# A change to a kernel

A Trainium2 kernel in raw Bass. Each change is traced through the code before it is run; then its result is given, and at the end why.

## The inputs

The reference program's inputs, by name, type and shape:

~~~text
x: float32 [32, 64, 512]
ctx_4096: float32 [32, 64, 512]
g_xattn: float32 [2]
g_ffn: float32 [2]
L0_xattn_Wq: float32 [64, 64]
L0_xattn_bq: float32 [64]
L0_xattn_Wk: float32 [64, 64]
L0_xattn_bk: float32 [64]
L0_xattn_Wv: float32 [64, 64]
L0_xattn_bv: float32 [64]
L0_xattn_Wo: float32 [64, 64]
L0_xattn_bo: float32 [64]
L0_ffn_gate_w: float32 [16, 512]
L0_ffn_w_gate_up: float32 [16, 256, 512]
L0_ffn_w_down: float32 [16, 512, 128]
L0_ffn_shared_w_gate_up: float32 [1024, 512]
L0_ffn_shared_w_down: float32 [512, 512]
L1_xattn_Wq: float32 [64, 64]
L1_xattn_bq: float32 [64]
L1_xattn_Wk: float32 [64, 64]
L1_xattn_bk: float32 [64]
L1_xattn_Wv: float32 [64, 64]
L1_xattn_bv: float32 [64]
L1_xattn_Wo: float32 [64, 64]
L1_xattn_bo: float32 [64]
L1_ffn_qweight: int32 [8, 512, 16]
L1_ffn_lut4: float32 [512, 16]
L1_ffn_lut8: float32 [512, 256]
L1_ffn_bias: float32 [512]
~~~

## The kernel

This version passes the check below. Parts that the changes do not touch are left out, as marked.

~~~python
from contextlib import ExitStack
import concourse.bass as bass
from concourse import mybir
P = 128
B, C, T = 32, 64, 512
TILES = B * C // P
TC = T // P
HEADS0, WINDOW = 8, 16
HD = C // HEADS0
GROUPS = 2 * HEADS0
LEFT = WINDOW // 2
PADDED = T + WINDOW - 1
HEADS1 = 8
LH = T // HEADS1
EXPERTS, EI, SI = 16, 128, 512
SLOT_TILES = 48
# ... lines 17 to 20 left out
WL_BANKS = 0, 1, 6, 7
# ... lines 22 to 25 left out
ACT = mybir.ActivationFunctionType
AX = mybir.AxisListType
# ... lines 28 to 40 stand in the diff
def later(i, first=1):
    return not (isinstance(i, int) and i < first)
def follows(i, n):
    return not (isinstance(i, int) and i + n >= TILES)
def build(nc, a):
    ctx = ExitStack()
    with ctx:
# ... lines 48 to 51 left out
        X = sb("X", [P, TILES, T])
        w_att = sb("w_att", [P, 8, P])
        bias_att = sb("bias_att", [P, 8])
        ident = sb("ident", [P, P])
        gates = sb("gates", [P, 4])
        gbias = sb("gbias", [P, 2])
# ... lines 58 to 63 left out
        ctx_t = sb("ctx_t", [P, T])
        xn = sb("xn", [P, T])
        xo = sb("xo", [P, T])
# ... lines 67 to 75 left out
        ps = ctx.enter_context(nc.psum_tensor("ps", [P, 8, 512], F32))
        used = {}
        def carve(area, key, n):
            at = used.get(key, 0)
# ... lines 80 to 82 left out
        w_shared = sb("w_shared", [P, TC * 2 * SI + 4 * T])
        w_sgu = w_shared[:, 0:TC * 2 * SI].rearrange("p (k n) -> p k n", k=TC)
        w_sdn = w_shared[:, TC * 2 * SI:].rearrange("p (k n) -> p k n", k=4)
        w1 = lambda n: carve(work, 1, n)
        late = w_exp[:, EXPERTS - LATE_EXPERTS:, :].rearrange("p e n -> p (e n)")
        w1l = lambda n: carve(late, "1l", n)
# ... lines 89 to 103 stand in the diff
        ssum = w1(CT)
        srec = w1(CT)
        lg = w1(EXPERTS)
# ... lines 107 to 118 stand in the diff
        chosen = w2(TILES * EXPERTS).rearrange("p (i e) -> p i e", e=EXPERTS)
        prod = w2(TILES * 2 * EXPERTS).rearrange("p (i k e) -> p i k e", k=2, e=EXPERTS)
        pos = w2(TILES * 2)
        base = w2(TILES * 2)
# ... lines 123 to 132 left out
        first = w2(EXPERTS)
# ... lines 134 to 178 left out
        bqk = w3(2 * P).rearrange("p (a o) -> p a o", a=2)
        bias_ffn = w3(T)
# ... lines 181 to 199 stand in the diff
                experts_known picked_ready added
                y_col wl_turned wlT_ready const3_loaded gated_bias bias_added y1_gathered y2_gathered q3_done k3_done xn_ready
# ... lines 202 to 204 left out
        for u in range(UNROLL):
            for name in "gathered turned xT_ready gu_done th2_done act2_ready act2_turned act2T_ready dn_done ysb_ready y_stored col_ready".split():
                S[f"{name}{u}"] = sem(f"{name}{u}")
        s = type("Sems", (), S)
        def S_(name):
# ... lines 210 to 231 stand in the diff
        @block.sync
        def _(sp):
            def load(dst, src, sm=s.small_loaded):
                sp.dma_start(dst, src).then_inc(sm, 16)
            load(X[:, 0, :], x_rows[0:P, :], s.x_loaded)
            load(ctx_t[:, :], c_rows[0:P, :], s.ctx_loaded)
            sp.wait_ge(s.zeroed, 1)
# ... lines 239 to 265 stand in the diff
                sp.dma_start(w_exp[:, bass.ds(e, 1), TC * 2 * EI:], a["w_dn"][bass.ds(e * P, P), :]).then_inc(done, 16)
# ... lines 267 to 296 stand in the diff
            for h in range(2):
                rows = slice(h * C, (h + 1) * C)
                load(w_att[rows, 4:8, rows], a["w_att1"], s.layer1_loaded)
            turn(0, before=False)
            with sp.Fori(1, EXPERTS - LATE_EXPERTS) as i:
                turn(i)
            with sp.Fori(EXPERTS - LATE_EXPERTS, TILES - 2) as i:
# ... lines 304 to 314 stand in the diff
                load_expert(e, s.late_loaded)
            with sp.Fori(0, TURNS) as it:
                for u in range(UNROLL):
                    sp.wait_ge(S_(f"ysb_ready{u}"), it + 1)
                    sp.dma_start(y_rows[:, bass.ds(UNROLL * it + u, 1), :], ysb[u]).then_inc(S_(f"y_stored{u}"), 16)
# ... lines 320 to 343 left out
        def _(pool):
            pool.memset(w_att[:, :, :], 0.0).then_inc(s.zeroed, 1)
            pool.memset(consts[:, 0:1], -0.5).then_inc(s.iota_done, 1)
            pool.memset(k_pad, 0.0).then_inc(s.iota_done, 1)
            pool.memset(v_pad, 0.0).then_inc(s.iota_done, 1)
            pool.iota(iota16, pattern=[[1, EXPERTS]], base=0, channel_multiplier=0,
                      allow_small_or_imprecise_dtypes=True).then_inc(s.iota_done, 1)
            pool.memset(ident[:, :], 0.0).then_inc(s.ident_done, 1)
# ... lines 352 to 357 stand in the diff
                pool.tensor_scalar(veps[:, :], mv[:, 1:2], EPS, None, ALU.add).then_inc(s.veps_ready, 1)
                pool.wait_ge(s.veps_ready, 1)
                pool.sem_clear(s.veps_ready)
                pool.tensor_tensor(rstd[:, :], veps[:, :], consts[:, 0:1], ALU.pow).then_inc(s.rstd_ready, 1)
            def add_ffn(i):
# ... lines 363 to 382 stand in the diff
                      allow_small_or_imprecise_dtypes=True).then_inc(s.tri_ready, 1)
            pool.iota(slot_no, pattern=[[1, SLOT_TILES]], base=0, channel_multiplier=0,
                      allow_small_or_imprecise_dtypes=True).then_inc(s.tri_ready, 1)
            pool.iota(row_no, pattern=[[1, P]], base=0, channel_multiplier=0,
                      allow_small_or_imprecise_dtypes=True).then_inc(s.tri_ready, 1)
            pool.iota(codes, pattern=[[1, CODES]], base=0, channel_multiplier=0,
                      allow_small_or_imprecise_dtypes=True).then_inc(s.tri_ready, 1)
            pool.memset(low_bits.bitcast(mybir.dt.uint8), 1).then_inc(s.tri_ready, 1)
            pool.wait_ge(s.tri_ready, 7)
# ... lines 392 to 398 stand in the diff
            pool.wait_ge(s.x2_stored, 16 * TILES)
            for c in POOL_CHOICES:
                pool.tensor_scalar(to_tile[:, c, :], slot_no, base[:, c:c + 1], token[:, c // 2:c // 2 + 1],
                                   ALU.is_equal, ALU.mult).then_inc(s.p_to_tile_ready, 1)
# ... lines 403 to 459 left out
        def _(act_e):
            sc = act_e
            sc.dma_start(gates[:, 0:4], a["gate4"].partition_broadcast(P)).then_inc(s.small_loaded, 16)
            for h in range(2):
                sc.dma_start(bias_att[h * C:(h + 1) * C, :], a["b_att"]).then_inc(s.small_loaded, 16)
# ... lines 465 to 487 stand in the diff
            def gate_ffn(i):
# ... lines 489 to 529 stand in the diff
            def copy_xT(it, u):
                sc.wait_ge(S_(f"turned{u}"), it + 1)
                sc.activation(xT[u], ps[:, u % 2, :], ACT.Copy).then_inc(S_(f"xT_ready{u}"), 1)
# ... lines 533 to 559 left out
            def copy_v(i):
                sc.wait_ge(s.v_done, i + 1)
                sc.activation(vv[0], ps[:, 4, :], ACT.Identity, bias=bias_att[:, 6:7]).then_inc(s.v3_copied, 1)
                for h in range(2):
                    rows, other = slice(h * C, (h + 1) * C), slice((1 - h) * C, (2 - h) * C)
                    sc.activation(vv[1][other], ps[rows, 4, :], ACT.Identity,
                                  bias=bias_att[rows, 6:7]).then_inc(s.v3_copied, 1)
# ... lines 567 to 569 left out
            def turn3(i):
# ... lines 571 to 580 left out
                sc.activation(xo[:, :], ps[:, 6, :], ACT.Identity, bias=gbias[:, 1:2],
                              scale=gates[:, 1:2]).then_inc(s.xo3_ready, 1)
# ... lines 583 to 595 left out
        def _(dve):
# ... lines 597 to 605 left out
            def root_in():
                dve.wait_ge(s.rstd_ready, 1)
                dve.sem_clear(s.rstd_ready)
            def normalise(src, out, done):
                dve.tensor_scalar(out, src, mv[:, 0:1], rstd[:, :], ALU.subtract, ALU.mult).then_inc(done, 1)
            def row_tile(i):
                return X[:, bass.ds(i, 1), :].squeeze(1)
            sv = ps[:, 0:2, :].rearrange("p b (w t) -> p (b w) t", t=CT)
# ... lines 614 to 646 stand in the diff
            def sum_exps(i):
                dve.wait_ge(s.exp_done, i + 1)
                dve.tensor_reduce(ssum, dv.rearrange("p w t -> p t w"), AX.X, ALU.add).then_inc(s.a_link, 1)
# ... lines 650 to 691 stand in the diff
                normalise(row_tile(i), x2, s.b_normed)
# ... lines 693 to 695 left out
                part_statistics(row_tile(i))
# ... lines 697 to 707 stand in the diff
                dve.max(top, lg).then_inc(s.top_ready, 1)
            def top_experts(i):
                dve.wait_ge(s.top_ready, 1)
                dve.sem_clear(s.top_ready)
                dve.max_index(topi, top, lg).then_inc(s.r_link, 1)
                dve.tensor_tensor(margin[:, bass.ds(i, 1)], top[:, 1:2], top[:, 0:1], ALU.subtract).then_inc(s.r_link, 1)
            def expert_numbers(i):
                dve.wait_ge(s.r_link, R_LINKS * i + 2)
                dve.tensor_copy(topf, topi[:, 0:2]).then_inc(s.r_link, 1)
            def mark_experts(i):
                dve.wait_ge(s.r_link, R_LINKS * i + 3)
                for k in range(2):
                    dve.tensor_scalar(onehot[:, bass.ds(i, 1), k, :].squeeze(1), iota16, topf[:, k:k + 1], None,
# ... lines 721 to 744 stand in the diff
            dve.wait_ge(s.gates_done, 1)
            for n in range(2):
                dve.tensor_tensor(gbias[:, n:n + 1], bias_att[:, 4 * n + 3:4 * n + 4], gates[:, n:n + 1],
                                  ALU.mult).then_inc(s.gbias_done, 1)
            turn(0, before=False)
# ... lines 750 to 757 stand in the diff
            def link(ins):
                links[0] += 1
                ins.then_inc(s.c_link, 1)
                dve.wait_ge(s.c_link, links[0])
            dve.wait_ge(s.r_link, R_LINKS * TILES)
            dve.wait_ge(s.routed, TILES)
# ... lines 764 to 772 left out
            for n, d in enumerate((1, 2, 4, 8)):
                dst = scan[(n + 1) % 2]
# ... lines 775 to 785 left out
            for n, d in enumerate((1, 2, 4, 8)):
                dst = cum[n % 2]
# ... lines 788 to 807 left out
            half = 24
# ... lines 809 to 938 left out
        def _(pe):
            def mm(out, lhsT, rhs, start=True, stop=True, **kw):
                return pe.matmul(out, lhsT, rhs, start=start, stop=stop, **kw)
            def turn4(out, src, done):
# ... lines 943 to 1053 stand in the diff
                if c in POOL_CHOICES:
                    pe.wait_ge(s.p_to_tile_ready, by_pool)
                else:
                    pe.wait_ge(s.d_to_tile_ready, c + 1 - by_pool)
                ins = mm(ps[:, 1, 0:SLOT_TILES], to_row[:, c, :], to_tile[:, c, :], c == 0, c == 2 * TILES - 1)
            ins.then_inc(s.ids_summed, 1)
# ... lines 1060 to 1079 left out
            def expert_turn(it):
# ... lines 1081 to 1088 left out
                for u in range(UNROLL):
                    e = expert_of(it, u)
                    pe.wait_ge(S_(f"xT_ready{u}"), it + 1)
                    for k in range(TC):
                        ins = mm(ps[:, 2 + u, 0:2 * EI], xT[u][:, k * P:(k + 1) * P],
# ... lines 1094 to 1101 left out
            def q3(i):
                pe.wait_ge(s.xn_ready, i + 1)
                for j in range(TC):
                    ins = mm(ps[:, 2, j * P:(j + 1) * P], xn[:, j * P:(j + 1) * P], w_att[:, 4, :])
                ins.then_inc(s.q3_done, 1)
            def k3(i):
                pe.wait_ge(s.ctx_loaded, 16 * (TILES + 1 + i))
                for j in range(TC):
                    ins = mm(ps[:, 3, j * P:(j + 1) * P], ctx_t[:, j * P:(j + 1) * P], w_att[:, 5, :])
# ... lines 1111 to 1115 left out
            def scores(i):
                pe.wait_ge(s.qk3_ready, 2)
                pe.sem_clear(s.qk3_ready)
                for f in range(2):
                    rows = slice(f * LH, (f + 1) * LH)
                    for b in range(2):
                        for j in range(TC):
                            at = slice(j * P + b * C, j * P + (b + 1) * C)
                            ins = mm(ps[b * C:(b + 1) * C, f, j * C:(j + 1) * C], qT[rows, at], kT[rows, at])
                ins.then_inc(s.s3_done, 1)
# ... lines 1126 to 1202 left out
    def by_rows(w, chunks):
        return w.T.reshape(chunks, P, w.shape[0]).transpose(1, 0, 2)
# ... lines 1205 to 1228 left out
~~~

## The check

Each version is built for the chip and then run in the instruction-level simulator with its race detector on. The run must end, and the outputs must be finite and agree with the reference within bounds. A version can fail by a data race, a semaphore race, a deadlock, NaN or inf, wrong values, a read of memory that it has not written, or a refusal by the build. The simulator fills memory that was never written with NaN and refuses most reads of bytes that still belong to an earlier tile. The race detector takes semaphore waits and drains, with what follows from them, as order. Queue order serves between TensorE's matmuls and transposes, except in the row-tile case below; on another engine it does not order a compute instruction's write after an earlier compute instruction's read, whatever the distance. It also counts as data races, when nothing orders them, two engines on one PSUM bank and 32-partition quadrant, reads included; two matmuls from different row tiles of one tiling mode into one bank and quadrant; and two Pool instructions in which different Q7 cores both read or both write the same 16 partitions, the cores being counted from each operand's start partition. A wait on an engine's compute instruction covers its earlier compute instructions. Most reads of SBUF or PSUM bytes last written under another tensor's name are refused, padding included.

## Change 1, to the kernel above

~~~diff
--- before.py
+++ after.py
@@ -28,13 +28,12 @@
 F32, F16, I32, U32 = mybir.dt.float32, mybir.dt.float16, mybir.dt.int32, mybir.dt.uint32
 CT = 64
 CHUNKS = T // CT
-HALO = CT + WINDOW - 1
-PAIRS = WINDOW // 2
-QK_DVE = tuple(range(PAIRS))
-AV_DVE = tuple(range(PAIRS))
-N_DVE = len(QK_DVE) + len(AV_DVE)
-SD = 5
-NZ = 3
+ROUNDS = 8
+QK_STEPS = ((0, 0, 2, 0), (0, 2, 2, 2), (1, 0, 4, 4), (2, 0, 4, 8), (0, 0, 4, 12))
+QK_OF_GROUP = 2, 3, 4, 5
+AV_SLOTS = (1, 0), (1, 1), (2, 0), (2, 1), (0, 0), (0, 1), (1, 0), (1, 1)
+GW = 4
+SLOT = GW * T
 A_LINKS = 3
 R_LINKS = 4
 LATE_EXPERTS = 5
@@ -89,15 +88,14 @@
         q = w1(T)
         k_pad = w1(PADDED + 1)
         v_pad = w1(PADDED + 1)
-        q2 = w1(HD * CT)
-        k2 = w1(HD * HALO)
-        v2 = w1(HD * HALO)
         diff = w1(WINDOW * CT)
+        heads = w1(2 * P).rearrange("p (f g j) -> p f g j", f=2, g=4)
+        spread = w1(2 * P).rearrange("p (f c) -> p f c", f=2)
         attended = used[1]
         x2 = w1(T)
         x2T = w1(T)
         th = w1(T)
-        act = th
+        actT = w1(T)
         w_router = w1(TC * EXPERTS).rearrange("p (k e) -> p k e", k=TC)
         iota16 = w1(EXPERTS)
         smax = w1(CT)
@@ -107,12 +105,9 @@
         top = w1(8)
         topi = w1(8).bitcast(U32)
         topf = w1(2)
-        actT = x2T
-        o2 = w1(T)
-        oT = w1(T)
+        xo2 = w1(T)
         xffn = w1(T)
-        zd = [w1l(2 * HD * CT) for _ in range(NZ)]
-        sd = [w1l(HD * CT) for _ in range(SD)]
+        zr = [w1l(SLOT) for _ in range(3)]
         w2 = lambda n: carve(work, 2, n)
         tri = w2(P)
         ones = w2(P)
@@ -181,19 +176,16 @@
         x2_rows = nc.dram_tensor("x2_rows", [B * C, T], F32, kind="Internal").ap()
         y_slots = nc.dram_tensor("y_slots", [SLOTS, T], F32, kind="Internal").ap()
         y_rows = y_slots.rearrange("(r s) d -> r s d", s=SLOT_TILES)
-        q_dram = nc.dram_tensor("q_dram", [TILES, CHUNKS, P, CT], F32, kind="Internal").ap()
-        kv_dram = [nc.dram_tensor(f"{n}_dram", [TILES, CHUNKS, P, HALO], F32, kind="Internal").ap() for n in "kv"]
-        o_dram = nc.dram_tensor("o_dram", [TILES, CHUNKS, P, CT], F32, kind="Internal").ap()
         x_rows = a["x"].rearrange("b c t -> (b c) t")
         c_rows = a["ctx"].rearrange("b c t -> (b c) t")
         o_rows = a["out"].rearrange("b c t -> (b c) t")
         S = {}
         for name in """zeroed small_loaded layer1_loaded shared_loaded iota_done ident_done gates_done gbias_done x_loaded ctx_loaded
-                experts_loaded stats_ready veps_ready rstd_ready a_normed b_normed normed projected copied
-                q_stored k_stored v_stored q2_loaded k2_loaded v2_loaded o_stored oT_loaded late_loaded
-                d_product d_pair d_summed
-                diff_read exp_done wo_done xo_ready o2_ready
-                x1_ready a_link x2_stored x2_turned x2T_ready logits_done logits_read r_link routed g_done u_done
+                experts_loaded stats_ready veps_ready rstd_ready a_normed b_normed normed
+                late_loaded
+                heads_done heads_turned spread_ready q_projected k_projected v_projected q_copied k_copied v_copied
+                qk_done d_done diff_read exp_done p_ready bc_done av_read w_done r_read xo2_ready x1_done
+                x1_ready a_link x2_stored x2_turned x2T_ready logits_done logits_read r_link routed gated g_done u_done
                 tanh_done act_ready act_turned actT_ready down_done xffn_ready ffn_added
                 c_link tri_ready numbers_ready ranked slots_ready e1_done to_row_ready d_to_tile_ready p_to_tile_ready
                 ids_summed ids_ready tables_loaded
@@ -210,22 +202,11 @@
             return S[name]
         def windows(t, start, n, step, width):
             return bass.AP(t.tensor, t.offset + start, [list(t.ap[0]), [step, n], [1, width]])
-        def shifted(t, w):
-            return bass.AP(t.tensor, t.offset + w, [list(t.ap[0]), [1, 2], [HALO, HD], [1, CT]])
-        def last_use(n, buffers, count):
-            return max(m for m in range(count) if m % buffers == n % buffers) + 1 - count
-        bcast_q = q2.rearrange("p (d t) -> p d t", d=HD).unsqueeze(1).broadcast_to([P, 2, HD, CT])
-        def bcast_p(c):
-            return diff.rearrange("p (w t) -> p w t", t=CT)[:, 2 * c:2 * c + 2, :].unsqueeze(2).broadcast_to([P, 2, HD, CT])
-        def halves(z, qk):
-            if qk:
-                v = z.rearrange("p (w h n) -> p w h n", w=2, h=2)
-                return v[:, :, 0, :], v[:, :, 1, :]
-            return z[:, 0:HD * CT], z[:, HD * CT:]
-        def lo_out(t, qk):
-            return t.rearrange("p (w n) -> p w n", w=2) if qk else t
-        def by_rows(dram, i, width):
-            return dram[bass.ds(i, 1)].squeeze(0).rearrange("c (g d) t -> (c g) d t", d=HD)
+        def chunk_windows(t, start):
+            return bass.AP(t.tensor, t.offset + start, [list(t.ap[0]), [CT, 4], [1, GW], [1, CT]])
+        def half_slot(n):
+            slot, h = AV_SLOTS[n]
+            return zr[slot][:, h * (SLOT // 2):(h + 1) * (SLOT // 2)]
         N_FIRST = 2 + 2 + 1
         N_LAYER1 = 2
         block = ctx.enter_context(nc.Block())
@@ -239,27 +220,11 @@
             for h in range(2):
                 rows = slice(h * C, (h + 1) * C)
                 load(w_att[rows, 0:4, rows], a["w_att0"])
-            def store_qkv(i):
-                for n, (pad, done) in enumerate(((q, s.q_stored), (k_pad, s.k_stored), (v_pad, s.v_stored))):
-                    sp.wait_ge(s.copied, 3 * i + n + 1)
-                    rows = (q_dram, *kv_dram)[n][bass.ds(i, 1)].squeeze(0).rearrange("c r t -> r c t")
-                    sp.dma_start(rows, windows(pad, 0, CHUNKS, CT, HALO) if n else
-                                 q.rearrange("p (c t) -> p c t", t=CT)).then_inc(done, 16)
-            def load_qk(i):
-                sp.wait_ge(s.q_stored, 16 * (i + 1))
-                if later(i):
-                    sp.wait_ge(s.d_product, N_DVE * (i - 1) + len(QK_DVE))
-                sp.dma_start(q2.rearrange("p (d t) -> p d t", d=HD), by_rows(q_dram, i, CT)).then_inc(s.q2_loaded, 16)
-                sp.wait_ge(s.k_stored, 16 * (i + 1))
-                sp.dma_start(k2.rearrange("p (d t) -> p d t", d=HD), by_rows(kv_dram[0], i, HALO)).then_inc(s.k2_loaded, 16)
-            def load_v(i):
-                sp.wait_ge(s.v_stored, 16 * (i + 1))
-                sp.dma_start(v2.rearrange("p (d t) -> p d t", d=HD), by_rows(kv_dram[1], i, HALO)).then_inc(s.v2_loaded, 16)
             def load_x(i):
                 sp.wait_ge(s.x_loaded, 16 * i)
                 sp.dma_start(X[:, bass.ds(i, 1), :], x_rows[bass.ds(i * P, P), :]).then_inc(s.x_loaded, 16)
             def load_ctx(i):
-                sp.wait_ge(s.projected, 3 * i)
+                sp.wait_ge(s.v_projected, i)
                 sp.dma_start(ctx_t[:, :], c_rows[bass.ds(i * P, P), :]).then_inc(s.ctx_loaded, 16)
             def load_expert(e, done=s.experts_loaded):
                 sp.dma_start(w_exp[:, bass.ds(e, 1), 0:TC * 2 * EI], a["w_gu"][bass.ds(e * P, P), :]).then_inc(done, 16)
@@ -267,30 +232,16 @@
             def store_x2(i):
                 sp.wait_ge(s.b_normed, i + 1)
                 sp.dma_start(x2_rows[bass.ds(i * P, P), :], x2).then_inc(s.x2_stored, 16)
-            def turn_o(i):
-                sp.wait_ge(s.o2_ready, i + 1)
-                sp.dma_start(o_dram[bass.ds(i, 1)].squeeze(0).rearrange("c r t -> (c r t)").rearrange("(p n) -> p n", p=P),
-                             o2).then_inc(s.o_stored, 16)
-                sp.wait_ge(s.o_stored, 16 * (i + 1))
-                sp.dma_start(oT.rearrange("p (c t) -> p c t", t=CT),
-                             o_dram[bass.ds(i, 1)].squeeze(0).rearrange("c r t -> r c t")).then_inc(s.oT_loaded, 16)
-            def turn(i, before=True, after=True, expert=True):
-                load_v(i)
+            def turn(i, before=True, expert=True):
+                if follows(i, 1):
+                    load_ctx(i + 1)
                 if expert:
                     load_expert(i)
-                if after:
-                    store_qkv(i + 1)
-                    load_qk(i + 1)
+                if follows(i, 2):
+                    load_x(i + 2)
                 if before:
                     store_x2(i - 1)
-                if after and not (isinstance(i, int) and i == TILES - 2):
-                    load_ctx(i + 2)
-                    load_x(i + 2)
-                turn_o(i)
             load_x(1)
-            store_qkv(0)
-            load_qk(0)
-            load_ctx(1)
             load(w_router, a["w_router"], s.shared_loaded)
             load(w_sgu, a["w_sgu"], s.shared_loaded)
             load(w_sdn, a["w_sdn"], s.shared_loaded)
@@ -304,11 +255,11 @@
                 turn(i, expert=False)
             last = TILES - 1
             turn(TILES - 2, expert=False)
-            turn(last, after=False, expert=False)
+            turn(last, expert=False)
             store_x2(last)
-            sp.wait_ge(s.projected, 3 * TILES)
+            sp.wait_ge(s.v_projected, TILES)
             sp.dma_start(ctx_t[:, :], c_rows[0:P, :]).then_inc(s.ctx_loaded, 16)
-            sp.wait_ge(s.d_summed, N_DVE * TILES)
+            sp.wait_ge(s.w_done, 4 * TILES)
             load(lut, a["lut4"], s.tables_loaded)
             load(words, a["words"], s.tables_loaded)
             for e in range(EXPERTS - LATE_EXPERTS, EXPERTS):
@@ -352,6 +303,17 @@
             pool.wait_ge(s.ident_done, 1)
             pool.affine_select(out=ident[:, :], in_=ident[:, :], compare_op=ALU.not_equal, fill=1.0, base=0,
                                pattern=[[-1, P]], channel_multiplier=1).then_inc(s.ident_done, 1)
+            pool.memset(heads, 0.0).then_inc(s.heads_done, 1)
+            pool.wait_ge(s.heads_done, 1)
+            for f in range(2):
+                mine = heads[:, f, :, 16 * f:16 * (f + 1)]
+                pool.memset(mine, 1.0).then_inc(s.heads_done, 1)
+                pool.wait_ge(s.heads_done, 3 * f + 2)
+                pool.affine_select(out=mine, in_=mine, compare_op=ALU.is_ge, fill=0.0, base=0,
+                                   pattern=[[0, 4], [-HD, 16]], channel_multiplier=1).then_inc(s.heads_done, 1)
+                pool.wait_ge(s.heads_done, 3 * f + 3)
+                pool.affine_select(out=mine, in_=mine, compare_op=ALU.is_ge, fill=0.0, base=HD - 1,
+                                   pattern=[[0, 4], [HD, 16]], channel_multiplier=-1).then_inc(s.heads_done, 1)
             def root():
                 pool.wait_ge(s.stats_ready, 1)
                 pool.sem_clear(s.stats_ready)
@@ -363,20 +325,18 @@
                 pool.wait_ge(s.xffn_ready, i + 1)
                 pool.tensor_tensor(X[:, bass.ds(i, 1), :], X[:, bass.ds(i, 1), :], xffn.unsqueeze(1),
                                    ALU.add).then_inc(s.ffn_added, 1)
-            def turn(i, before2=True, before=True, after=True):
+            def turn(i, before=True, after=True):
                 if after:
                     root()
                 if before:
                     root()
-                if before2:
-                    add_ffn(i - 2)
+                    add_ffn(i - 1)
             root()
-            turn(0, before2=False, before=False)
-            turn(1, before2=False)
-            with pool.Fori(2, TILES - 1) as i:
+            turn(0, before=False)
+            with pool.Fori(1, TILES - 1) as i:
                 turn(i)
             turn(TILES - 1, after=False)
-            pool.wait_ge(s.d_summed, N_DVE * TILES)
+            pool.wait_ge(s.w_done, 4 * TILES)
             pool.memset(ones, 1.0).then_inc(s.tri_ready, 1)
             pool.memset(tri, 1.0).then_inc(s.tri_ready, 1)
             pool.iota(token, pattern=[[P, TILES]], base=0, channel_multiplier=1,
@@ -392,7 +352,6 @@
             pool.affine_select(out=tri, in_=tri, compare_op=ALU.is_ge, fill=0.0, base=-1,
                                pattern=[[1, P]], channel_multiplier=-1).then_inc(s.tri_ready, 1)
             root()
-            add_ffn(TILES - 2)
             pool.wait_ge(s.slots_ready, 1)
             add_ffn(TILES - 1)
             pool.wait_ge(s.ffn_added, TILES)
@@ -465,23 +424,34 @@
             sc.wait_ge(s.small_loaded, 16 * N_FIRST)
             sc.activation(gates[:, :], gates[:, :], ACT.Tanh).then_inc(s.gates_done, 1)
             def turned(i):
-                if later(i):
-                    sc.wait_ge(s.down_done, i)
                 sc.wait_ge(s.x2_turned, i + 1)
-                sc.activation(x2T, ps[:, 7, :], ACT.Copy).then_inc(s.x2T_ready, 1)
-            def copy_projected(i, n):
-                dst = (q, k_pad[:, LEFT:LEFT + T], v_pad[:, LEFT:LEFT + T])[n]
-                if later(i):
-                    sc.wait_ge((s.q_stored, s.k_stored, s.v_stored)[n], 16 * i)
-                sc.wait_ge(s.projected, 3 * i + n + 1)
-                sc.activation(dst, ps[:, (4, 5, 4)[n], :], ACT.Identity,
-                              bias=bias_att[:, n:n + 1]).then_inc(s.copied, 1)
+                sc.activation(x2T, ps[:, 2, :], ACT.Copy).then_inc(s.x2T_ready, 1)
+            def copy_q(i):
+                sc.wait_ge(s.q_projected, i + 1)
+                if later(i):
+                    sc.wait_ge(s.d_done, 4 * i)
+                sc.activation(q, ps[:, 4, :], ACT.Identity, bias=bias_att[:, 0:1]).then_inc(s.q_copied, 1)
+            def copy_k(i):
+                sc.wait_ge(s.k_projected, i + 1)
+                sc.activation(k_pad[:, LEFT:LEFT + T], ps[:, 5, :], ACT.Identity, bias=bias_att[:, 1:2]).then_inc(s.k_copied, 1)
+            def copy_v(i):
+                sc.wait_ge(s.v_projected, i + 1)
+                if later(i):
+                    sc.wait_ge(s.w_done, 4 * i)
+                sc.activation(v_pad[:, LEFT:LEFT + T], ps[:, 7, :], ACT.Identity, bias=bias_att[:, 2:3]).then_inc(s.v_copied, 1)
+            def gate_swapped(i):
+                sc.wait_ge(s.w_done, 4 * (i + 1))
+                if later(i):
+                    sc.wait_ge(s.x1_done, i)
+                for h in range(2):
+                    rows, other = slice(h * C, (h + 1) * C), slice((1 - h) * C, (2 - h) * C)
+                    sc.activation(xo2[other], ps[rows, 5, :], ACT.Identity, bias=gbias[rows, 0:1],
+                                  scale=gates[rows, 0:1]).then_inc(s.xo2_ready, 1)
             def gate(i):
                 sc.wait_ge(s.g_done, i + 1)
-                sc.activation(th, ps[:, 2, :], ACT.Tanh, scale=0.5).then_inc(s.tanh_done, 1)
-            def act_copy(i):
-                sc.wait_ge(s.act_turned, i + 1)
-                sc.activation(actT, ps[:, 7, :], ACT.Copy).then_inc(s.actT_ready, 1)
+                if later(i):
+                    sc.wait_ge(s.act_ready, i)
+                sc.activation(th, ps[:, 6, :], ACT.Tanh, scale=0.5).then_inc(s.tanh_done, 1)
             def exps(i):
                 sc.wait_ge(s.diff_read, i + 1)
                 sc.activation(diff, diff, ACT.Exp, scale=HD ** -0.5).then_inc(s.exp_done, 1)
@@ -489,41 +459,34 @@
                 sc.wait_ge(s.down_done, i + 1)
                 if later(i):
                     sc.wait_ge(s.ffn_added, i)
-                sc.activation(xffn, ps[:, 3, :], ACT.Copy, scale=gates[:, 2:3]).then_inc(s.xffn_ready, 1)
-            def gate_attention(i):
-                sc.wait_ge(s.wo_done, i + 1)
-                sc.activation(xo[:, :], ps[:, 5, :], ACT.Identity, bias=gbias[:, 0:1],
-                              scale=gates[:, 0:1]).then_inc(s.xo_ready, 1)
-            def turn(i, before2=True, before=True, after=True):
+                sc.activation(xffn, ps[:, 6, :], ACT.Copy, scale=gates[:, 2:3]).then_inc(s.xffn_ready, 1)
+            def turn(i, before=True, after=True):
                 if before:
-                    gate_attention(i - 1)
-                exps(i)
-                if before2:
-                    gate_ffn(i - 2)
-                if after:
-                    copy_projected(i + 1, 0)
-                    copy_projected(i + 1, 1)
+                    gate_swapped(i - 1)
+                copy_v(i)
                 if before:
                     turned(i - 1)
+                    gate(i - 1)
+                exps(i)
                 if after:
-                    copy_projected(i + 1, 2)
+                    copy_q(i + 1)
+                    copy_k(i + 1)
                 if before:
-                    gate(i - 1)
-                    act_copy(i - 1)
+                    gate_ffn(i - 1)
             sc.wait_ge(s.iota_done, 4)
-            for n in range(3):
-                copy_projected(0, n)
-            turn(0, before2=False, before=False)
+            copy_q(0)
+            copy_k(0)
+            sc.wait_ge(s.heads_turned, 2)
+            for f in range(2):
+                sc.activation(spread[:, f, :], ps[:, 6, f * P:(f + 1) * P], ACT.Copy).then_inc(s.spread_ready, 1)
+            turn(0, before=False)
             sc.wait_ge(s.gbias_done, 2)
-            turn(1, before2=False)
-            with sc.Fori(2, TILES - 1) as i:
+            with sc.Fori(1, TILES - 1) as i:
                 turn(i)
             turn(TILES - 1, after=False)
-            gate_attention(TILES - 1)
-            gate_ffn(TILES - 2)
+            gate_swapped(TILES - 1)
             turned(TILES - 1)
             gate(TILES - 1)
-            act_copy(TILES - 1)
             gate_ffn(TILES - 1)
             sc.wait_ge(s.slots_ready, 1)
             sc.activation(e1, margin[:, :], ACT.Exp).then_inc(s.e1_done, 1)
@@ -614,33 +577,22 @@
             dv = diff.rearrange("p (w t) -> p w t", t=CT)
             def per_window(t):
                 return t.unsqueeze(1).broadcast_to([P, WINDOW, CT])
-            def product(i, n, in0, in1):
-                if n >= NZ:
-                    dve.wait_ge(s.d_pair, N_DVE * i + n - NZ + 1)
-                elif later(i):
-                    dve.wait_ge(s.d_pair, N_DVE * i + last_use(n, NZ, N_DVE))
-                dve.tensor_tensor(zd[n % NZ].rearrange("p (w d t) -> p w d t", w=2, d=HD), in0, in1,
-                                  ALU.mult).then_inc(s.d_product, 1)
-            def pair(i, n, qk):
-                dve.wait_ge(s.d_product, N_DVE * i + n + 1)
-                if n >= SD:
-                    dve.wait_ge(s.d_summed, N_DVE * i + n - SD + 1)
-                elif later(i):
-                    dve.wait_ge(s.d_summed, N_DVE * i + last_use(n, SD, N_DVE))
-                lo, hi = halves(zd[n % NZ], qk)
-                dve.tensor_tensor(lo_out(sd[n % SD], qk), lo, hi, ALU.add).then_inc(s.d_pair, 1)
-            def qk_products(i, after):
-                dve.wait_ge(s.q2_loaded, 16 * (i + 1))
-                dve.wait_ge(s.k2_loaded, 16 * (i + 1))
-                for n, c in enumerate(QK_DVE):
-                    product(i, n, bcast_q, shifted(k2, 2 * c))
-                    if n == 3 and later(i):
-                        scale_o(i - 1)
-                    if n:
-                        pair(i, n - 1, True)
-                pair(i, len(QK_DVE) - 1, True)
+            def qk(i, n):
+                slot, at, nw, w = QK_STEPS[n]
+                if n == 0:
+                    dve.wait_ge(s.q_copied, i + 1)
+                    dve.wait_ge(s.k_copied, i + 1)
+                if n == 0 and later(i):
+                    dve.wait_ge(s.w_done, 4 * i - 1)
+                if n == 2 and later(i):
+                    dve.wait_ge(s.w_done, 4 * i)
+                if n == 4:
+                    dve.wait_ge(s.d_done, 4 * i + 1)
+                dve.tensor_tensor(zr[slot][:, at * T:(at + nw) * T].rearrange("p (w t) -> p w t", w=nw),
+                                  q.unsqueeze(1).broadcast_to([P, nw, T]), windows(k_pad, w, nw, 1, T),
+                                  ALU.mult).then_inc(s.qk_done, 1)
             def scores_max(i):
-                dve.wait_ge(s.d_summed, N_DVE * i + len(QK_DVE))
+                dve.wait_ge(s.d_done, 4 * (i + 1))
                 dve.tensor_reduce(smax, sv.rearrange("p w t -> p t w"), AX.X, ALU.max).then_inc(s.a_link, 1)
                 dve.wait_ge(s.a_link, A_LINKS * i + 1)
                 dve.tensor_tensor(dv, sv, per_window(smax), ALU.subtract).then_inc(s.diff_read, 1)
@@ -650,42 +602,33 @@
             def invert_sums(i):
                 dve.wait_ge(s.a_link, A_LINKS * i + 2)
                 dve.reciprocal(srec, ssum).then_inc(s.a_link, 1)
-            def scale_o(i):
+            def normalise_exps(i):
                 dve.wait_ge(s.a_link, A_LINKS * (i + 1))
-                dve.wait_ge(s.d_summed, N_DVE * (i + 1))
-                if later(i):
-                    dve.wait_ge(s.o_stored, 16 * i)
-                dve.tensor_tensor(o2.rearrange("p (d t) -> p d t", d=HD), ps[:, 6, :].rearrange("p (d t) -> p d t", d=HD),
-                                  srec.unsqueeze(1).broadcast_to([P, HD, CT]), ALU.mult).then_inc(s.o2_ready, 1)
-            def av_products(i, before):
-                dve.wait_ge(s.v2_loaded, 16 * (i + 1))
-                dve.wait_ge(s.exp_done, i + 1)
-                for m, c in enumerate(AV_DVE):
-                    n = len(QK_DVE) + m
-                    product(i, n, bcast_p(c), shifted(v2, 2 * c))
-                    if m == 2 and before:
-                        top_logits(i - 1)
-                    if m == 3 and before:
-                        expert_numbers(i - 1)
-                    if m:
-                        pair(i, n - 1, False)
-                    if m == 1 and before:
-                        copy_logits(i - 1)
-                    if m == 2 and before:
-                        top_experts(i - 1)
-                    if m == 3 and before:
-                        mark_experts(i - 1)
-                        gating(i - 1)
-                pair(i, N_DVE - 1, False)
-            def residual(i, meanwhile=lambda: None):
-                dve.wait_ge(s.xo_ready, i + 1)
-                dve.tensor_tensor(X[:, bass.ds(i, 1), :], X[:, bass.ds(i, 1), :], xo[:, :].unsqueeze(1),
+                dve.tensor_tensor(dv, dv, per_window(srec), ALU.mult).then_inc(s.p_ready, 1)
+            def av(i, n):
+                m, par = divmod(n, 2)
+                if n == 0:
+                    dve.wait_ge(s.v_copied, i + 1)
+                if n == 6:
+                    dve.wait_ge(s.w_done, 4 * i + 1)
+                dve.wait_ge(s.bc_done, ROUNDS * i + n + 1)
+                dve.tensor_tensor(half_slot(n).rearrange("p (w c t) -> p c w t", w=GW, c=4),
+                                  ps[:, 2 * par:2 * par + 2, :].rearrange("p b (h w t) -> p (b h) w t", h=2, w=GW),
+                                  chunk_windows(v_pad, 4 * CT * par + GW * m), ALU.mult).then_inc(s.av_read, 1)
+            def residual(i):
+                dve.wait_ge(s.w_done, 4 * (i + 1))
+                dve.scalar_tensor_tensor(X[:, bass.ds(i, 1), :], ps[:, 4:5, :], gates[:, 0:1], X[:, bass.ds(i, 1), :],
+                                         ALU.mult, ALU.add).then_inc(s.r_read, 1)
+                dve.wait_ge(s.r_read, i + 1)
+                dve.wait_ge(s.xo2_ready, 2 * (i + 1))
+                dve.tensor_tensor(X[:, bass.ds(i, 1), :], X[:, bass.ds(i, 1), :], xo2.unsqueeze(1),
                                   ALU.add).then_inc(s.x1_ready, 1)
                 dve.wait_ge(s.x1_ready, 1)
                 dve.sem_clear(s.x1_ready)
                 statistics(row_tile(i))
-                meanwhile()
+            def finish_residual(i):
                 root_in()
+                dve.sem_inc(s.x1_done, 1)
                 if later(i):
                     dve.wait_ge(s.x2_stored, 16 * i)
                     dve.wait_ge(s.x2_turned, i)
@@ -697,11 +640,11 @@
             def finish_start(i):
                 root_in()
                 if later(i):
-                    dve.wait_ge(s.projected, 3 * i)
+                    dve.wait_ge(s.q_projected, i)
                 normalise(row_tile(i), xn[:, :], s.a_normed)
             def copy_logits(i):
                 dve.wait_ge(s.logits_done, i + 1)
-                dve.tensor_copy(lg, ps[:, 7, 0:EXPERTS]).then_inc(s.logits_read, 1)
+                dve.tensor_copy(lg, ps[:, 3, 0:EXPERTS]).then_inc(s.logits_read, 1)
             def top_logits(i):
                 dve.wait_ge(s.logits_read, i + 1)
                 dve.tensor_copy(held[:, :], lg[:, 0:1])
@@ -721,24 +664,38 @@
                                       ALU.is_equal).then_inc(s.r_link if k else s.routed, 1)
             def gating(i):
                 dve.wait_ge(s.tanh_done, i + 1)
-                dve.scalar_tensor_tensor(th, th, 1.0, ps[:, 2, :], ALU.add, ALU.mult).then_inc(s.u_done, 1)
-                dve.wait_ge(s.u_done, 2 * (i + 1))
-                dve.scalar_tensor_tensor(act, th, 0.5, ps[:, 3, :], ALU.mult, ALU.mult).then_inc(s.act_ready, 1)
+                dve.scalar_tensor_tensor(th, th, 1.0, ps[:, 6, :], ALU.add, ALU.mult).then_inc(s.gated, 1)
+                dve.wait_ge(s.gated, i + 1)
+                dve.wait_ge(s.u_done, i + 1)
+                if later(i):
+                    dve.wait_ge(s.down_done, i)
+                dve.scalar_tensor_tensor(actT, th, 0.5, ps[:, 7, :], ALU.mult, ALU.mult).then_inc(s.act_ready, 1)
             dve.wait_ge(s.iota_done, 4)
             def turn(i, before=True, after=True):
-                qk_products(i, after)
                 if after:
                     start(i + 1)
                     aggregate()
-                scores_max(i)
+                qk(i, 0)
                 if after:
                     finish_start(i + 1)
                 if before:
-                    residual(i - 1, lambda: sum_exps(i))
-                else:
-                    sum_exps(i)
+                    residual(i - 1)
+                qk(i, 1)
+                if before:
+                    finish_residual(i - 1)
+                for n in range(2, len(QK_STEPS)):
+                    qk(i, n)
+                scores_max(i)
+                if before:
+                    copy_logits(i - 1)
+                    gating(i - 1)
+                sum_exps(i)
                 invert_sums(i)
-                av_products(i, before)
+                normalise_exps(i)
+                for n in range(ROUNDS):
+                    if before and n < 4:
+                        (top_logits, top_experts, expert_numbers, mark_experts)[n](i - 1)
+                    av(i, n)
             start(0)
             aggregate()
             finish_start(0)
@@ -750,8 +707,8 @@
             with dve.Fori(1, TILES - 1) as i:
                 turn(i)
             turn(TILES - 1, after=False)
-            scale_o(TILES - 1)
             residual(TILES - 1)
+            finish_residual(TILES - 1)
             for step in (copy_logits, top_logits, top_experts, expert_numbers, mark_experts):
                 step(TILES - 1)
             links = [0]
@@ -943,111 +900,146 @@
                 for j in range(4):
                     ins = pe.transpose(out[:, j * P:(j + 1) * P], src[:, j * P:(j + 1) * P], ident[:, :])
                 ins.then_inc(done, 1)
-            def project(i, n):
-                if n == 0:
-                    pe.wait_ge(s.a_normed, i + 1)
-                    if later(i):
-                        pe.wait_ge(s.copied, 3 * i)
-                    mm(ps[:, 4, :], w_att[:, 0, :], xn[:, :]).then_inc(s.projected, 1)
-                elif n == 1:
-                    pe.wait_ge(s.ctx_loaded, 16 * (i + 1))
-                    if later(i, 2):
-                        pe.wait_ge(s.xo_ready, i - 1)
-                    mm(ps[:, 5, :], w_att[:, 1, :], ctx_t[:, :]).then_inc(s.projected, 1)
-                else:
-                    pe.wait_ge(s.copied, 3 * i + 1)
-                    mm(ps[:, 4, :], w_att[:, 2, :], ctx_t[:, :]).then_inc(s.projected, 1)
-            def add_pair(i, n):
-                pe.wait_ge(s.d_pair, N_DVE * i + n + 1)
-                return sd[n % SD], s.d_summed
-            def scores(i):
-                for c in range(PAIRS):
-                    zz, done = add_pair(i, c)
-                    if c == 0 and later(i):
-                        pe.wait_ge(s.diff_read, i)
-                    zz = zz.rearrange("p (w d t) -> p w d t", w=2, t=CT)
-                    for d in range(HD // 2):
-                        ins = mm(ps[:, c // 4, c % 4 * 2 * CT:(c % 4 + 1) * 2 * CT], ident[:, :], zz[:, :, d, :],
-                                 d == 0, d == HD // 2 - 1)
-                    ins.then_inc(done, 1)
-            def outputs(i, c):
-                zz, done = add_pair(i, len(QK_DVE) + c)
-                if c == 0 and later(i):
-                    pe.wait_ge(s.o2_ready, i)
-                mm(ps[:, 6, :], ident[:, :], zz, c == 0, c == PAIRS - 1).then_inc(done, 1)
-            def wo(i):
-                pe.wait_ge(s.oT_loaded, 16 * (i + 1))
-                mm(ps[:, 5, :], w_att[:, 3, :], oT).then_inc(s.wo_done, 1)
+            def project_q(i):
+                pe.wait_ge(s.a_normed, i + 1)
+                if later(i, 2):
+                    pe.wait_ge(s.r_read, i - 1)
+                mm(ps[:, 4, :], w_att[:, 0, :], xn[:, :]).then_inc(s.q_projected, 1)
+            def project_k(i):
+                pe.wait_ge(s.ctx_loaded, 16 * (i + 1))
+                if later(i, 2):
+                    pe.wait_ge(s.xo2_ready, 2 * (i - 1))
+                mm(ps[:, 5, :], w_att[:, 1, :], ctx_t[:, :]).then_inc(s.k_projected, 1)
+            def project_v(i):
+                if later(i, 2):
+                    pe.wait_ge(s.act_ready, i - 1)
+                mm(ps[:, 7, :], w_att[:, 2, :], ctx_t[:, :]).then_inc(s.v_projected, 1)
+            def scores(i, g):
+                pe.wait_ge(s.qk_done, QK_OF_GROUP[g])
+                if g == 3:
+                    pe.sem_clear(s.qk_done)
+                slot = zr[g % 3].rearrange("p (w t) -> p w t", w=GW)
+                for f in range(2):
+                    for c in range(4):
+                        at = (2 * c + f) * CT
+                        ins = mm(ps[32 * c:32 * (c + 1), g // 2, g % 2 * GW * CT:(g % 2 + 1) * GW * CT],
+                                 heads[:, f, 0, :], slot[:, :, at:at + CT], f == 0, f == 1)
+                ins.then_inc(s.d_done, 1)
+            def spread_step(n, k):
+                m, par = divmod(n, 2)
+                f, c = k // 2, 2 * par + k % 2
+                rows = slice(32 * c, 32 * (c + 1))
+                return mm(ps[:, c, f * GW * CT:(f + 1) * GW * CT], spread[rows, f, :],
+                          diff[rows, m * GW * CT:(m + 1) * GW * CT])
+            def out_step(n, r, w):
+                m, par = divmod(n, 2)
+                rows = slice(r * C, (r + 1) * C)
+                to = r if w % 2 == 0 else 1 - r
+                return mm(ps[to * C:(to + 1) * C, 4 + w % 2, par * 4 * CT:(par + 1) * 4 * CT], w_att[rows, 3, rows],
+                          half_slot(n)[rows, w * 4 * CT:(w + 1) * 4 * CT], n == 0 and w < 2, n == ROUNDS - 1 and w >= 2)
+            def outputs(i, before, after):
+                pe.wait_ge(s.p_ready, 1)
+                pe.sem_clear(s.p_ready)
+                for k in range(4):
+                    first = spread_step(0, k)
+                    second = spread_step(1, k)
+                first.then_inc(s.bc_done, 1)
+                second.then_inc(s.bc_done, 1)
+                if after:
+                    pe.wait_ge(s.q_copied, i + 2)
+                    pe.wait_ge(s.k_copied, i + 2)
+                for n in range(ROUNDS):
+                    pe.wait_ge(s.av_read, n + 1)
+                    if n == ROUNDS - 1:
+                        pe.sem_clear(s.av_read)
+                    for k in range(4):
+                        if n + 2 < ROUNDS:
+                            ins = spread_step(n + 2, k)
+                        out_step(n - 1 if n % 2 else n, 0 if n % 2 else 1, k)
+                    if n + 2 < ROUNDS:
+                        ins.then_inc(s.bc_done, 1)
+                    if n % 2:
+                        for k in range(4):
+                            out_step(n, 0, k)
+                            ins = out_step(n, 1, k)
+                        ins.then_inc(s.w_done, 1)
             def turn_x2(i):
                 pe.wait_ge(s.b_normed, i + 1)
-                turn4(ps[:, 7, :], x2, s.x2_turned)
+                turn4(ps[:, 2, :], x2, s.x2_turned)
             def route(i):
                 pe.wait_ge(s.x2T_ready, i + 1)
                 for k in range(TC):
-                    ins = mm(ps[:, 7, 0:EXPERTS], x2T[:, k * P:(k + 1) * P], w_router[:, k, :], k == 0, k == TC - 1)
+                    ins = mm(ps[:, 3, 0:EXPERTS], x2T[:, k * P:(k + 1) * P], w_router[:, k, :], k == 0, k == TC - 1)
                 ins.then_inc(s.logits_done, 1)
-            def gate_up(i, n):
-                half, k = divmod(n, TC)
-                if n == TC and later(i):
+            def gate_up(i, half, f):
+                if f == 0 and half == 0 and later(i):
                     pe.wait_ge(s.xffn_ready, i)
-                ins = mm(ps[:, 2 + half, :], x2T[:, k * P:(k + 1) * P], w_sgu[:, k, half * SI:(half + 1) * SI], k == 0, k == TC - 1)
-                if k == TC - 1:
+                for k in range(TC):
+                    at = half * SI + f * P
+                    ins = mm(ps[:, 6 + half, f * P:(f + 1) * P], w_sgu[:, k, at:at + P], x2T[:, k * P:(k + 1) * P],
+                             k == 0, k == TC - 1)
+                if f == 3:
                     ins.then_inc(s.u_done if half else s.g_done, 1)
-            def turn_act(i):
-                pe.wait_ge(s.act_ready, i + 1)
-                pe.wait_ge(s.logits_read, i + 1)
-                turn4(ps[:, 7, :], act, s.act_turned)
-            def down(i):
-                pe.wait_ge(s.actT_ready, i + 1)
-                for k in range(4):
-                    ins = mm(ps[:, 3, :], actT[:, k * P:(k + 1) * P], w_sdn[:, k, :], k == 0, k == 3)
-                ins.then_inc(s.down_done, 1)
+            def down(i, f):
+                if f == 0:
+                    pe.wait_ge(s.act_ready, i + 1)
+                ins = mm(ps[:, 6, :], actT[:, f * P:(f + 1) * P], w_sdn[:, f, :], f == 0, f == 3)
+                if f == 3:
+                    ins.then_inc(s.down_done, 1)
             pe.wait_ge(s.small_loaded, 16 * N_FIRST)
             pe.wait_ge(s.ident_done, 2)
-            def turn(i, before2=True, before=True, after=True):
-                scores(i)
-                if before:
-                    wo(i - 1)
-                if before2:
-                    down(i - 2)
-                if after:
-                    project(i + 1, 0)
-                    project(i + 1, 1)
+            def turn(i, before=True, after=True):
+                project_v(i)
+                scores(i, 0)
                 if before:
                     turn_x2(i - 1)
+                    route(i - 1)
+                    gate_up(i - 1, 0, 0)
+                scores(i, 1)
+                if before:
+                    for f in range(1, 4):
+                        gate_up(i - 1, 0, f)
+                scores(i, 2)
+                if before:
+                    pe.wait_ge(s.v_copied, i + 1)
+                    for f in range(2):
+                        gate_up(i - 1, 1, f)
+                scores(i, 3)
+                if before:
+                    for f in range(2, 4):
+                        gate_up(i - 1, 1, f)
                 if after:
-                    project(i + 1, 2)
+                    project_q(i + 1)
+                    project_k(i + 1)
                 if before:
-                    route(i - 1)
-                    for n in range(2 * TC):
-                        gate_up(i - 1, n)
-                for c in range(PAIRS):
-                    outputs(i, c)
-                    if before and c == 5:
-                        turn_act(i - 1)
-            for n in range(3):
-                project(0, n)
-            turn(0, before2=False, before=False)
+                    for f in range(4):
+                        down(i - 1, f)
+                outputs(i, before, after)
+            project_q(0)
+            project_k(0)
+            pe.wait_ge(s.heads_done, 7)
+            for f in range(2):
+                pe.transpose(ps[:, 6, f * P:(f + 1) * P], heads[:, f, :, :].rearrange("p g j -> p (g j)"),
+                             ident[:, :]).then_inc(s.heads_turned, 1)
+            pe.wait_ge(s.spread_ready, 2)
+            turn(0, before=False)
             pe.wait_ge(s.shared_loaded, 16 * 3)
-            turn(1, before2=False)
-            with pe.Fori(2, TILES - 1) as i:
+            with pe.Fori(1, TILES - 1) as i:
                 turn(i)
             turn(TILES - 1, after=False)
-            wo(TILES - 1)
-            down(TILES - 2)
             turn_x2(TILES - 1)
             route(TILES - 1)
-            for n in range(TC):
-                gate_up(TILES - 1, n)
+            for f in range(4):
+                gate_up(TILES - 1, 0, f)
             pe.wait_ge(s.tri_ready, 8)
             pe.wait_ge(s.c_link, 1)
             flat = chosen.rearrange("p i e -> p (i e)")
             mm(ps[:, 0, 0:TILES * EXPERTS], tri, flat)
             mm(ps[:, 1, 0:TILES * EXPERTS], ones, flat).then_inc(s.ranked, 1)
-            for n in range(TC, 2 * TC):
-                gate_up(TILES - 1, n)
-            turn_act(TILES - 1)
-            down(TILES - 1)
+            for f in range(4):
+                gate_up(TILES - 1, 1, f)
+            for f in range(4):
+                down(TILES - 1, f)
             for c in range(2 * TILES):
                 pe.wait_ge(s.to_row_ready, c + 1)
                 by_pool = sum(n <= c for n in POOL_CHOICES)
~~~

### Trace

1. Hunks in diff order.
- Constants: the window/pair set goes; ROUNDS=8, QK_STEPS, QK_OF_GROUP, AV_SLOTS, GW=4 and SLOT=2048 come.
- Work area: q2/k2/v2 out; heads and spread (256 each) in; actT and xo2 become own buffers.
- Late area: zd/sd become three zr slots.
- DRAM scratch for q, k, v, o is removed, and the semaphore list changes.
- Helpers chunk_windows and half_slot.
- SP: no q/k/v/o turns; load_ctx waits v_projected; tail waits w_done.
- Pool: builds heads; add_ffn(i-1).
- ACT: copy_q/k/v, gate_swapped, banks 2, 4, 5, 6, 7.
- DVE: qk, normalise_exps, av, residual, gating.
- PE: scores by head matmul, spread, outputs into banks 4/5, FFN in banks 6/7.

2. Space. zr takes 3*2048 = 6144 floats. An expert row is TC*2*EI = 1024 plus a down part of 512, so five late experts give 7680. It fits. After `attended`, x2, x2T, th, actT, xo2, xffn replace x2, x2T, th, o2, oT, xffn: equal. `attended` itself falls from 512+1056+512+632+632+1024 = 4368 to 512+1056+1024+512 = 3104. Do w2 buffers written after w_done stay below it? The printed ones from tri to base sum to 1088; lines 123 to 178 are left out, so this stays unseen.

3. Pool heads. Memset gives heads_done 1. For f=0: memset 2, wait 2, select 3, wait 3, select 4. For f=1: 5, wait 5, 6, wait 6, 7. PE waits 7. The selects keep p-8j>=0 and 7-p+8j>=0, so column 16f+g is one where p//8==g. ACT copies the transposes from bank 6 after `heads_turned` 2, and PE waits `spread_ready` 2. All of heads and spread is written before use.

4. qk slots. Steps write slot 0 (windows 0-1, 2-3), slot 1 (4-7), slot 2 (8-11), slot 0 (12-15). The furthest k_pad element is 12+3+511 = 526, inside 528. Step 4 waits `d_done, 4 * i + 1`, the end of scores(i,0). For tile 1, step 0 waits w_done 3, which covers rounds 0 to 5, and slot 0 holds rounds 4 and 5. Step 2 waits 4, covering rounds 6 and 7 in slot 1. Slot 2 held rounds 2 and 3, also covered.

5. qk_done is cleared by PE after reaching 5. Could tile i+1's first increment meet the clear? DVE passes `d_done, 4 * (i + 1)` before then, and that matmul follows the clear on PE. p_ready is incremented again only after a later d_done; av_read only after a later bc_done. Each clear is ordered.

6. scores. Output partition 32c+16f+g takes chunk 2c+f. f=0 starts, f=1 accumulates in the same quadrant. g=1 starts in bank 0 again and clears bits, but group g=0 is complete and its data stays. K is 128, so no row-tile clash. Bank 0 of tile i+1 is written after outputs(i) waited av_read 8, and DVE's `sv` reads precede p_ready.

7. spread. Bank c is written only from row tile c, both f halves, so two row tiles never share a bank. Column half f of bank c holds chunk 2c+f. `"p b (h w t) -> p (b h) w t"` merges strides 512 and 256 cleanly. The v_pad operand reaches 256+12+192+3+63 = 526. Each av has one PSUM input. Round n+2 rewrites the banks of round n after `av_read, n + 1`; meanwhile DVE can only read the other pair.

8. bc_done. Two increments before the loop, six within, so 8 per tile, matching `ROUNDS * i + n + 1`. The first increment sits on spread_step(0,3), after all k of round 0 in PE order.

9. out_step. r=0 with even w writes bank 4 partitions 0-63; r=1 writes 64-127. Odd w writes bank 5 with halves exchanged. Each bank and quadrant sees one row tile. Are the written bits right? Round 0, w=0 and w=1 start and clear the bank there; w=2, 3 accumulate. Round 1 goes to columns 256-511 without start, over clear bits, so it overwrites; the Trainium skill's PSUM page states this per-element rule. For r=0, round 0 is issued at n=1, before round 1 of that r. Later m accumulate. The missing stop on columns 0-255 has no effect on hardware by the same page.

10. av slot reuse. Round 6 writes slot 1 half 0 and waits `w_done, 4 * i + 1`, given after both rounds 0 and 1 were consumed; round 7 follows. Rounds 4, 5 take slot 0 after scores(i,3), ordered by scores_max.

11. Banks 4/5. project_q(i+1) waits r_read i, residual(i-1)'s read. project_k(i+1) waits xo2_ready 2i. outputs(i) waits q_copied and k_copied i+2 before its first out_step. For i=0: project_q(1) has no residual wait, but qk_done already followed q_copied 1. On the last tile no projection remains.

12. Residual. Bank 4 times the gate goes into X, then `r_read` is waited, then xo2 is added. The bias enters once, through gate_swapped; the two halves of gbias were loaded alike. xo2 is rewritten after `x1_done, i`, incremented after the x1_ready wait.

13. FFN. gate_up makes SI rows by tokens, so actT needs no transpose, and down uses slices of it properly. Bank 6: tanh reads it, DVE's first gating reads it, down waits act_ready, the next gate_up waits xffn_ready. Bank 7: gate_up waits `v_copied, i + 1`, project_v(i) waits act_ready i-1, from gating(i-2). x2T: the old down_done wait is gone; `x2_turned, i + 1` covers PE's earlier gate_up reads. th: gate waits act_ready; actT: gating waits down_done.

14. Banks 2/3. turn_x2 and route follow scores(i,0), when all av reads of i-1 are done. copy_logits precedes p_ready, so spread into bank 3 is ordered.

15. Same-engine DVE rewrites. mv is read by finish_start's normalise and rewritten in residual's statistics; the r_read and x1_ready waits cover it. smax, srec, lg, topf are rewritten a turn later, after a_link waits. `dv` is scaled in place after `A_LINKS * (i + 1)`. rstd is rewritten by Pool after stats_ready, which covers the earlier read.

16. ACT overwrites. copy_k has no wait on readers of its own, but exps(i) waited diff_read, after every qk(i). copy_q adds d_done, copy_v w_done.

17. Deadlock, middle turn. DVE qk(i,0), residual(i-1), qk(i,1), normalise. PE: scores 0 at qk_done 2, turn_x2, gate_up, scores 1-3; bank 7 needs ACT copy_v, ahead of turned. ACT gate then exps; DVE scores_max, then gating with g and u ready; PE down, then outputs. Pool root, root, add_ffn(i-1) matches DVE's order. SP load_ctx(i+1) waits v_projected i+1, given at PE's turn start. No cycle.

18. Tail. Pool root for residual(15) follows tri; ACT gate_swapped(15) waits x1_done 15, reached. The c_link wait protects banks 0/1. gating(15) is not printed in either version; the later use of banks 6/7 is left out too.

19. Weighing. No printed line gives a fault. The riskiest new access is av round 6 overwriting slot 1 under PE's reads, closed by `dve.wait_ge(s.w_done, 4 * i + 1)`. What remains is the smaller `attended` against unseen w2 buffers, and unseen bank use after the tail. The forecast is a pass.

Verdict before the run: it passes the check (chance of passing: 77 in 100).

### Result

The version passed the check. It also gave the right result on a Trainium2 chip.

## Why change 1 passed

A near version failed with a data race:

~~~text
PsumBankConflict: PSUM bank conflict (core 0): Activation READ(ps) and the earlier PE WRITE(ps) both use PSUM bank 6, partitions 0-31, and nothing orders them: the earlier instruction is PE instruction #4 and engine Activation is only synchronized with PE instructions through #3.
Prior Instruction I-1756 :  PE Matmult out=[dt.float32@ps_set+3200:[[4096, 128], [1, 128]]] in=[dt.float32@ident_set:[[128, 128], [1, 128]], dt.float32@work_set+2720:[[10750, 128], [1, 128]]] start_tensor_calc=True stop_tensor_calc=True is_transpose=True tile_size=(128, 128) tile_position=(0, 0)  update:S[heads_turned]++1
[cut]
~~~

From that version to this one (the hunks that bear on the fault; 5 others are left out):

~~~diff
--- before.py
+++ after.py
@@ -477,6 +477,6 @@
             copy_q(0)
             copy_k(0)
+            sc.wait_ge(s.heads_turned, 2)
             for f in range(2):
-                sc.wait_ge(s.heads_turned, f + 1)
                 sc.activation(spread[:, f, :], ps[:, 6, f * P:(f + 1) * P], ACT.Copy).then_inc(s.spread_ready, 1)
             turn(0, before=False)
~~~

The easiest place to break is the start-up in bank 6. PE issues two transposes, into columns 0-127 and 128-255 of that bank; each increments `heads_turned`. ACT then copies both. `sc.wait_ge(s.heads_turned, 2)` before the loop puts both writes ahead of either read.

The near version waited `f + 1` inside the loop. Its first copy needed only the first increment, so it could read bank 6 while the second transpose was writing there. The message shows this: the PE write is a transpose at work_set+2720, the f=1 half of `heads` (512+528+528+1024 = 2592, plus 128), and ACT is synchronized only through the instruction before it. The columns are disjoint, but the PSUM page and the check forbid two engines on one bank and quadrant, whatever the columns.

In the steady loop, banks are handed over by waits. Spread round n+2 waits `av_read, n + 1`, and round 6 into slot 1 waits `dve.wait_ge(s.w_done, 4 * i + 1)`. The projections wait `r_read` and `xo2_ready`, while `project_v` waits `act_ready`. Each of banks 0-3 gets its spread from one row tile, and each half of banks 4 and 5 gets its output sums from one row tile. The simulator and chip passes are for this version; the near version on a chip is not run.

The trace in hindsight. The forecast was right. Steps 4 to 11 decided it: slot reuse, cleared semaphores, row tiles and bank handovers, and their numbers recount (526 against 528, eight `bc_done` per tile, `w_done` 3 covering rounds 0 to 5). Step 3 cites "after `heads_turned` 2", the line that matters in the near version, but uses it only for data written before use; it never says that count 1 would collide in bank 6. Steps 2 and 18 left doubts on unprinted lines, the `w2` buffers beyond `attended` and the late use of banks 6 and 7; the pass shows that neither fails this check.

To carry over. When two PE writes go to different columns of one PSUM bank and another engine copies the pieces out, check that the first copy waits for the last write into that bank and quadrant, not only for its own columns, or that the later write waits for that copy.
